# A change to a kernel

A Trainium2 kernel in raw Bass. Each change is traced through the code before it is run; then its result is given, and at the end why.

## The inputs

From the reference program:

~~~python
kernel_name = 'mk_xattn_ffn_d2_seqx_r8_b5cb1b'
~~~

The reference program's inputs, by name, type and shape:

~~~text
x: float32 [4, 512, 128]
ctx_1024: float32 [4, 77, 128]
mask_Bx1xSxS2_ik1: int32 [4, 1, 512, 77]
L0_xattn_W_q: float32 [128, 128]
L0_xattn_b_q: float32 [128]
L0_xattn_W_k: float32 [128, 128]
L0_xattn_b_k: float32 [128]
L0_xattn_W_v: float32 [128, 128]
L0_xattn_b_v: float32 [128]
L0_xattn_W_o: float32 [128, 128]
L0_xattn_b_o: float32 [128]
L0_ffn_ln1_g: float32 [128]
L0_ffn_ln1_b: float32 [128]
L0_ffn_ln2_g: float32 [128]
L0_ffn_ln2_b: float32 [128]
L0_ffn_wq: float32 [128, 128]
L0_ffn_bq: float32 [128]
L0_ffn_wk: float32 [128, 128]
L0_ffn_bk: float32 [128]
L0_ffn_wv: float32 [128, 128]
L0_ffn_bv: float32 [128]
L0_ffn_wo: float32 [128, 128]
L0_ffn_bo: float32 [128]
L0_ffn_gate_w: float32 [128, 8]
L0_ffn_gate_b: float32 [8]
L0_ffn_w1: float32 [8, 128, 512]
L0_ffn_b1: float32 [8, 512]
L0_ffn_w2: float32 [8, 512, 128]
L0_ffn_b2: float32 [8, 128]
L1_xattn_Wq: float32 [128, 128]
L1_xattn_bq: float32 [128]
L1_xattn_Wkv: float32 [128, 256]
L1_xattn_bkv: float32 [256]
L1_xattn_Wo: float32 [128, 128]
L1_xattn_bo: float32 [128]
L1_ffn_w_router: float32 [128]
L1_ffn_W1: float32 [128, 512]
L1_ffn_b1: float32 [512]
L1_ffn_W2: float32 [512, 128]
L1_ffn_b2: float32 [128]
~~~

## The kernel

This version passes the check below. Parts that the changes do not touch are left out, as marked.

~~~python
from contextlib import ExitStack
import concourse.bass as bass
from concourse import mybir
F32 = mybir.dt.float32
BF16 = mybir.dt.bfloat16
I32 = mybir.dt.int32
ALU = mybir.AluOpType
ACT = mybir.ActivationFunctionType
AX = mybir.AxisListType
B, S, D, SC = 4, 512, 128, 77
H = 16
DK = D // H
P = 128
NT = S // P
G, HG = 4, 4
W4 = HG * SC
RUNS = [(0, 103), (103, 103), (205, 103)]
RW = 103
NE, F = 8, 512
NF = F // P
TOPK = S // 2
EPS = 1e-5
CORNER = SC - 1
BIG = 2.0 ** 60
MOE_BIG = 2.0 ** 100
QSCALE = DK ** -0.5
PARTS0 = 80
SLOTS = 4
LEAD = 3
VW = DK + 1
VPAD = 32 - VW
HOT_ROWS = 104
ITEMS = NT + NE - 1
UNITS = (ITEMS + 1) // 2
W1_SLOTS = 3
W_NAMES = ["q0", "k0", "k2", "v0", "v2", "o0", "v1", "o1", "q2", "o2"]
N_FIRST = 5
C_NAMES = ["bq0", "bk0", "bq2", "bk2", "g1", "c1", "g2", "c2", "bv0", "bv2"]
SMALL = [("c", len(C_NAMES)), ("cq1", G), ("ck1", G), ("fb1", NF), ("halfneg", NT), ("cmask", HG), ("falling", NE),
         ("slot_of", NT), ("tends", NT - 1), ("inner", NE - 1), ("items", NT + NE - 3), ("packing", 3 * (NT + NE - 3))]
R_NAMES = ["bo0", "bv1", "bo1", "bo2", "fb2", "router"]
TAKES = {
    "load": "S", "ctx": "TA", "ctxk": "TV", "ctxv": "TV", "mask": "VTA", "stats": "VG", "norm": "V", "residual": "G",
    "base": "G", "bias": "TV", "z": "TA", "q": "TA", "max": "TVV", "aux": "VTA", "exp": "TAA", "pv": "T", "strips": "A",
    "heads": "TV", "o": "TA", "attn": "TV", "qp": "TA", "kp": "TA", "v": "TV", "max1": "TV", "rows": "TV",
    "exp1": "TA", "pv1": "T", "strips1": "A", "heads1": "TV", "logit": "TV", "cum": "TV", "place": "TVV", "sort": "TA", "hots": "TA",
# ... lines 47 to 49 left out
BANKS = {
    "ctx": (1, "A"), "bias": (1, "V"), "ctxk": (1, "V"), "ctxv": (2, "V"), "mask": (1, "A"), "z": (1, "A"), "q": (1, "A"),
    "max": (4, "V"), "aux": (1, "A"), "exp": (4, "A"), "heads": (2, "V"), "o": (1, "A"), "attn": (1, "V"),
    "qp": (1, "A"), "kp": (1, "A"), "v": (1, "V"), "max1": (2, "V"), "rows": (1, "V"), "exp1": (2, "A"),
    "heads1": (1, "V"), "logit": (1, "V"), "cum": (1, "V"), "place": (1, "V"),
    "sort": (1, "A"), "hots": (1, "A"), "moe": (1, "V"), "up": (2, "A"), "rank": (1, "V"), "fup": (2, "A"),
}
KEPT = {"pv": (2, "strips"), "pv1": (1, "strips1"), "down": (1, "ys"), "fdown": (1, "sum")}
EMPTIES = {"strips": "A", "strips1": "A", "ys": "A", "sum": "V"}
class Step:
    def __init__(self, b, kind, a=0, x=0, glued=False):
        self.b, self.kind, self.a, self.x = b, kind, a, x
        self.glued = glued
        self.p = b % 2
        self.count = {}
        self.banks = []
        self.freed = []
        self.slots = []
        self.slots_freed = []
def context_attention(add, a):
    for x in range(NT):
        add("max", a, x)
    add("aux", a)
    for x in range(3):
# ... lines 74 to 81 left out
def self_attention(add):
    units, per = G * NT * 2, NT * 2
    emitted = 0
    def take(n, glued=False):
        nonlocal emitted
        for k in range(n):
            if emitted == units:
                return
            add("max1", 1, emitted, glued=glued or k % 2 == 1)
            emitted += 1
            for g in range(G):
                if emitted == min(per * (g + 1) + LEAD - 1, units):
                    add("rows", 1, g)
# ... lines 95 to 107 left out
        if e == 6:
            add("kp", 1, 3)
        if e < units:
            add("exp1", 1, e, glued=emitted == units and e % 2 == 1)
            take(1, glued=True)
        k = e - 3
        if k >= 0 and k % 2 == 0 and k // 2 < G * NT:
            add("pv1", 1, k // 2)
            if (k // 2) % NT == NT - 1:
                add("strips1", 1, (k // 2) // NT)
        k = e - 5
        if k >= 0 and k % per == per - 2 and k // per < G:
            add("heads1", 1, k // per)
    add("o", 1)
    add("attn", 1)
def first_half(b):
    steps = []
    def add(kind, a=0, x=0, glued=False):
        steps.append(Step(b, kind, a, x, glued))
    if b < 2:
        add("load")
    add("stats", 0)
    add("ctx")
    add("mask")
    add("norm", 0)
    add("ctxk")
    add("z", 0)
    add("q", 0)
    add("ctxv")
    if b == 0:
        add("bias")
    add("residual", 0)
    context_attention(add, 0)
    add("stats", 1)
    add("norm", 1)
    add("stats", 2)
    add("norm", 2)
    add("residual", 1)
    add("z", 1)
    add("qp", 1, 0)
    add("kp", 1, 0)
    self_attention(add)
    return steps
def second_half(b):
    steps = []
    def add(kind, a=0, x=0, glued=False):
        steps.append(Step(b, kind, a, x, glued))
    add("stats", 3)
    add("norm", 3)
    add("base")
    if b + 2 < B:
        steps.append(Step(b + 2, "load"))
    add("z", 2)
    add("logit")
    add("cum")
    add("place")
    add("sort")
    add("hots")
    for u in range(UNITS + 1):
        if u < UNITS:
            add("up", 0, u)
        if u >= 1:
            add("down", 0, u - 1)
    add("ys")
    add("moe")
    add("stats", 4)
    add("norm", 4)
    add("residual", 2)
    add("z", 3)
    add("q", 2)
    context_attention(add, 2)
    add("stats", 5)
    add("norm", 5)
    add("z", 4)
    add("score")
    add("fup", 0, 0)
    add("rank")
    add("fup", 0, 1)
    add("sigmoid")
    add("fdown", 0, 0)
    add("fdown", 0, 1)
    add("sum")
    add("out")
    return steps
TURNS = [
    2, 1, 1, 1, 1, 2, 3, 2, 8, 2, 1, 3, 2, 1, 9, 1, 3, 1, 21, 1, 3, 1, 8, 1, 5, 3, 3, 1, 3, 1, 3, 1, 7, 1, 2, 2,
    3, 1, 3, 1, 2, 2, 4, 1, 5, 1, 2, 3, 1, 1, 3, 1, 1, 1, 1, 1, 1, 3, 4, 1, 2, 2, 1, 1, 1, 1, 1, 1, 1, 2, 5, 3,
    1, 1, 2, 3, 2, 1, 1, 6, 2, 1, 2, 2, 1, 2, 1, 7, 1, 1, 3, 2, 1, 2, 1, 2, 1, 8, 1, 6, 2, 5, 1, 2, 1, 1, 1, 4,
    1, 1, 2, 1, 1, 1, 2, 5, 2, 1, 1, 4, 3, 5, 1, 1, 1, 1, 3, 1, 1, 2, 1, 4, 2, 2, 1, 3, 1, 2, 1, 1, 1, 1, 1, 3,
    3, 2, 1, 2, 2, 4, 1, 1, 1, 5, 1, 1, 2, 2, 1, 2, 1, 4, 1, 1, 3, 5, 2, 1, 2, 1, 1, 1, 2, 1, 2, 1, 1, 1, 2, 2,
    1, 1, 1, 1, 3, 1, 1, 4, 2, 4, 2, 3, 2, 2, 3, 2, 2, 1, 1, 1, 2, 2, 1, 2, 5, 8, 3, 2, 1, 1, 1, 1, 1, 2, 2, 2,
    1, 2, 1, 2, 1, 2, 4, 1, 2, 5, 1, 1, 3, 2, 1, 3, 1, 2, 2, 3, 1, 2, 3, 4, 3, 1, 1, 2, 2, 1, 1, 1, 1, 1, 1, 3,
    1, 1, 1, 1, 6, 2, 1, 1, 2, 5, 2, 1, 3, 2, 1, 1, 1, 4, 2, 2, 1, 2, 1, 2, 1, 4, 1, 1, 1, 2, 2, 1, 3, 1, 1, 1,
    1, 1, 1, 2, 2, 2, 1, 1, 2, 3, 1, 1, 1, 1, 1, 1, 3, 1, 1, 4]
def whole_order():
    streams = [[], []]
    for b in range(B):
        for s in first_half(b) + second_half(b):
            if s.glued:
                streams[b % 2][-1].append(s)
            else:
                streams[b % 2].append([s])
    order = []
    for k, n in enumerate(TURNS):
        for group in streams[k % 2][:n]:
            order += group
        del streams[k % 2][:n]
    assert not streams[0] and not streams[1]
    return order
ORDER = whole_order()
NAMED = {}
for _s in ORDER:
    assert (_s.b, _s.kind, _s.a, _s.x) not in NAMED, (_s.b, _s.kind, _s.a, _s.x)
    NAMED[_s.b, _s.kind, _s.a, _s.x] = _s
def number_steps():
    seen = {}
    for s in ORDER:
        for e in TAKES[s.kind]:
            seen[s.p, e] = seen.get((s.p, e), 0) + 1
            s.count[e] = seen[s.p, e]
def place_banks():
    when = [-1] * 8
    emptied = [None] * 8
    kept = {}
    taken = set()
    def choose(n):
        if n == 1:
            free = [k for k in range(8) if k not in taken]
            return [min(free, key=lambda k: (when[k], k))]
        free = [k for k in range(0, 8, 2) if k not in taken and k + 1 not in taken]
        pairs = sorted(free, key=lambda k: (max(when[k], when[k + 1]), k))[:n // 2]
        return [k + j for k in pairs for j in range(2)]
    def last(ends):
        latest = {}
        for e, p, n in ends:
            latest[e, p] = max(n, latest.get((e, p), 0))
        return [(e, p, n) for (e, p), n in latest.items()]
    for i, s in enumerate(ORDER):
        if s.kind in BANKS:
            n, e = BANKS[s.kind]
            s.banks = choose(n)
            s.freed = last([emptied[k] for k in s.banks if emptied[k]])
            for j, k in enumerate(s.banks):
                early = TAKES[s.kind].count(e) - 1 - j // 2 if n == 4 else 0
                when[k], emptied[k] = i, (e, s.p, s.count[e] - early)
        elif s.kind in KEPT:
            n, until = KEPT[s.kind]
            if (s.b, until) not in kept:
                kept[s.b, until] = choose(n)
                s.freed = last([emptied[k] for k in kept[s.b, until] if emptied[k]])
                taken.update(kept[s.b, until])
            s.banks = kept[s.b, until]
        elif s.kind in EMPTIES:
            s.banks = kept.pop((s.b, s.kind))
            for k in s.banks:
                when[k], emptied[k] = i, (EMPTIES[s.kind], s.p, s.count[EMPTIES[s.kind]])
                taken.discard(k)
USES_SLOT = ("exp", "exp1", "up", "fup")
def consumer_of(s):
    if s.kind == "exp":
        return NAMED[s.b, "pv", s.a, s.x]
    if s.kind == "exp1":
        return NAMED[s.b, "pv1", 1, s.x // 2]
    return NAMED[s.b, "down" if s.kind == "up" else "fdown", 0, s.x]
def place_slots():
    for p in range(2):
        units = [s for s in ORDER if s.p == p and s.kind in USES_SLOT for _ in range(2 if s.kind == "exp" else 1)]
        for n, s in enumerate(units):
            s.slots.append(n % SLOTS)
            s.slots_freed.append(consumer_of(units[n - SLOTS]) if n >= SLOTS else None)
number_steps()
place_banks()
place_slots()
UPS = [s for s in ORDER if s.kind == "up"]
def step(b, kind, a=0, x=0):
    return NAMED[b, kind, a, x]
def nth(e, b, kind, a=0, x=0):
    return NAMED[b, kind, a, x].count[e]
def build(nc, t):
    ctx = ExitStack()
    def sb(name, shape, dt=F32):
        return ctx.enter_context(nc.sbuf_tensor(name, shape, dt))
    def sem(name):
        return ctx.enter_context(nc.semaphore(name))
    with ctx:
        w_sb = sb("w_sb", [P, len(W_NAMES), D])
        W = {n: w_sb[:, k, :] for k, n in enumerate(W_NAMES)}
# ... lines 295 to 300 left out
        C = {n: Z["c"][:, k:k + 1] for k, n in enumerate(C_NAMES)}
# ... lines 302 to 307 left out
        R = {n: r_sb[:, k, :] for k, n in enumerate(R_NAMES)}
        gate_w = sb("gate_w", [P, NE])
        gate_b = sb("gate_b", [P, NE])
        w1 = sb("w1", [P, W1_SLOTS, 2, F])
        w2 = sb("w2", [P, NE, NF, D])
        fw1 = sb("fw1", [P, F])
        fw2 = sb("fw2", [P, NF, D])
        ub = sb("ub", [P, NE, F], BF16)
        b2p = sb("b2p", [P, D], BF16)
        ident = sb("ident", [P, P])
        squares = sb("squares", [P, 3, P], BF16)
        identb, before, onesb = (squares[:, k, :] for k in range(3))
        lower = sb("lower", [P, P])
        iota = sb("iota", [P, S])
        vmask = sb("vmask", [RW, 3, D])
        dm = sb("dm", [RW, 3, 32])
        al0 = sb("al0", [P, G, W4], BF16)
        al2 = sb("al2", [P, G, W4], BF16)
        cslope = sb("cslope", [SC, G, W4])
        corner = sb("corner", [SC, P])
        ones3 = sb("ones3", [SC, P], BF16)
        class Batch:
            def __init__(self, p):
                def own(name, shape, dt=F32):
                    return sb(f"{name}_{p}", shape, dt)
                self.xa = own("xa", [P, NT, D])
                self.xb = own("xb", [P, NT, D])
                self.xc = own("xc", [P, NT, D])
                self.res = own("res", [P, NT, D])
                self.z = own("z", [P, NT, D])
                self.zT = own("zT", [P, S])
                self.stats = own("stats", [P, NT, 6])
                self.meanvar = own("meanvar", [P, NT, 2])
                self.vareps = own("vareps", [P, NT])
                self.rstd = own("rstd", [P, NT])
                self.ctx_in = own("ctx_in", [SC, D])
                self.ctxT = own("ctxT", [P, HG, SC])
                self.kb = [own("kb0", [P, HG, SC]), None, own("kb2", [P, HG, SC])]
                self.vb = [own("vb0", [RW, 3, D]), None, own("vb2", [RW, 3, D])]
                self.mask_in = own("mask_in", [P, NT, SC], I32)
                self.aux = [own("aux0", [P, NT, P], BF16), None, own("aux2", [P, NT, P], BF16)]
                self.auxT = own("auxT", [P, S], BF16)
                self.negmax = own("negmax", [P, NT, H])
                self.negrest = own("negrest", [P, NT, H])
                self.q1 = own("q1", [P, G, S])
                self.k1 = own("k1", [P, G, S])
                self.qT = self.q1[:, 0, :]
                self.strips2 = self.k1[:, 0:2, :]
                self.strips1 = own("strips1", [P, S])
                self.vx = own("vx", [P, NT, H * VW + VPAD])
                self.nm = own("nm", [P, 2, NT, P])
                self.probs = own("probs", [P, SLOTS, 2, S])
                self.rden = own("rden", [P, NT, H])
                self.logit = own("logit", [P, NT, NE])
                self.top = own("top", [P, NT])
                self.pick = own("pick", [P, NT, NE])
                self.hot4 = own("hot4", [P, NT, 4, 32], BF16)
                self.onehot = own("onehot", [P, NT, NE], BF16)
                self.past = own("past", [P, NT, NE], BF16)
                self.pos = own("pos", [P, NT])
                self.over = own("over", [P, NE - 1, NT - 1])
                self.steps = own("steps", [P, NE - 1])
                self.crossed = own("crossed", [P, ITEMS - 2, NE - 1])
                self.cell = own("cell", [P, 2, ITEMS - 2])
                self.packs = own("packs", [P, 3, ITEMS - 2])
                self.packed = own("packed", [P, 3])
                self.path = own("path", [P, 3], I32)
                self.place = self.q1
                self.placeT = self.k1
                self.placeb = self.q1.rearrange("p t s -> p (t s)").bitcast(BF16).rearrange(
                    "p (t s w) -> p t s w", t=NT, w=2)[:, :, :, 1]
                self.zsT = self.zT
                self.ys = self.xc
                self.hotT = self.auxT
                self.junk = self.strips1
                self.score = own("score", [P, NT])
                self.counts = own("counts", [P, NT, 3])
                self.rank = own("rank", [P, NT])
                self.esig = own("esig", [P, NT])
                self.weight = own("weight", [P, NT])
        sets = [Batch(0), Batch(1)]
        spare = sets[1].probs.rearrange("p s k n -> p (s k n)")
        b1x, b2x = spare[:, 0:F], spare[:, F:F + D]
        bpart = spare[:, 1024:1024 + 3 * F // 2].bitcast(BF16).rearrange("p (r f) -> p r f", f=F)
        b2part = spare[:, 2048:2048 + 3 * D // 2].bitcast(BF16).rearrange("p (r f) -> p r f", f=D)
        pairs = [ctx.enter_context(nc.psum_tensor(f"pair{k}", [P, 2, 512], F32)) for k in range(4)]
        def one(q, k=0):
            return pairs[q.banks[k] // 2][:, q.banks[k] % 2, :]
        def two(q, k=0):
            return pairs[q.banks[2 * k] // 2]
        pe_done, act_done, dve_done, pool_done = (
            [sem(f"{n}_done_{p}") for p in range(2)] for n in ("pe", "act", "dve", "pool"))
        done = {"T": pe_done, "A": act_done, "V": dve_done, "G": pool_done}
        x_loaded, ctx_loaded, mask_loaded, stored = (
            [sem(f"{n}_{p}") for p in range(2)] for n in ("x_loaded", "ctx_loaded", "mask_loaded", "stored"))
        w1_loaded = [sem(f"w1_loaded_{k}") for k in range(W1_SLOTS)]
        consts, consts_ctx, consts_self, consts_later, cleared, set_up, dve_set_up, b_loaded, pool_chain, pool_later = (
            sem(n) for n in ("consts", "consts_ctx", "consts_self", "consts_later", "cleared", "set_up", "dve_set_up", "b_loaded", "pool_chain",
                             "pool_later"))
        chain = sem("dve_chain")
        N_CONST, N_CTX, N_SELF, N_LATER = 3, 4, 3, 12
        ub_flat = ub[:].rearrange("p e f -> p (e f)")
        w2_flat = w2[:].rearrange("p e n d -> p (e n d)")
        def w1_count(n):
            return 16 * sum(min(2, ITEMS - 2 * UPS[k].x) for k in range(n % W1_SLOTS, n + 1, W1_SLOTS))
        def path_cells(path):
            cells = [(0, 0)]
            for i in range(1, ITEMS - 1):
                e = (path[0] >> (3 * (i - 1))) & 7 if i < 6 else (path[1] >> (3 * (i - 6))) & 7
                cells.append(((path[2] >> (2 * (i - 1))) & 3 if len(path) > 2 else None, e))
            return cells + [(NT - 1, NE - 1)]
        block = ctx.enter_context(nc.Block())
        @block.sync
        def _(sp):
            def constants_of_later_steps():
                sp.wait_ge(cleared, 1)
                for dst, name in [(gate_w, "gate_w"), (iota, "iota"), (fw1, "fw1"), (fw2, "fw2"), (al2, "al2"),
                                  (cslope, "cslope"), (corner, "corner"), (lower, "lower"), (ones3, "ones3")]:
                    sp.dma_start(dst[:], t[name]).then_inc(consts_later, 16)
                sp.dma_start(gate_b[:], t["gate_b"].partition_broadcast(P)).then_inc(consts_later, 16)
                for k in range(1, 4):
                    sp.dma_start(b1x[32 * k:32 * k + NE], t["b1"]).then_inc(b_loaded, 16)
                    sp.dma_start(b2x[32 * k:32 * k + NE], t["b2"]).then_inc(b_loaded, 16)
                for e in range(NE):
                    sp.dma_start(ub[0:NE, e, :], t["moe_big"][:, e, :]).then_inc(b_loaded, 16)
                for k in range(2):
                    sp.dma_start(w2[:, 4 * k:4 * k + 4], t["w2"][:, 4 * k:4 * k + 4]).then_inc(consts_later, 16)
            def load(b):
                v, p = sets[b % 2], b % 2
                if b >= 2:
                    sp.wait_ge(dve_done[p], nth("V", b - 2, "norm", 3))
                    sp.wait_ge(pool_done[p], nth("G", b - 2, "base"))
                    sp.wait_ge(pe_done[p], nth("T", b - 2, "ctx"))
                    sp.wait_ge(dve_done[p], nth("V", b - 2, "mask"))
                sp.dma_start(v.xa[:], t["x"][b].rearrange("(t p) d -> p t d", p=P)).then_inc(x_loaded[p], 16)
                sp.dma_start(v.ctx_in[:], t["ctx"][b]).then_inc(ctx_loaded[p], 16)
                sp.dma_start(v.mask_in[:], t["mask"][b].rearrange("e (t p) k -> p (e t) k", p=P))\
                    .then_inc(mask_loaded[p], 16)
            load(0)
            sp.dma_start(ident[:], t["ident"]).then_inc(consts, 16)
            sp.dma_start(vmask[:], t["vmask"]).then_inc(consts_ctx, 16)
            sp.dma_start(dm[:], t["dm"]).then_inc(consts_ctx, 16)
            sp.dma_start(r_sb[:], t["r"].partition_broadcast(P)).then_inc(consts_self, 16)
            load(1)
            constants_of_later_steps()
            cells = {}
            for q in ORDER:
                if q.kind == "load" and q.b >= 2:
                    load(q.b)
                elif q.kind == "up":
                    n = UPS.index(q)
                    if n >= W1_SLOTS:
                        last = UPS[n - W1_SLOTS]
                        sp.wait_ge(pe_done[last.p], nth("T", last.b, "up", 0, last.x))
                    for i in range(2 * q.x, min(2 * q.x + 2, ITEMS)):
                        if i == 1:
                            sp.wait_ge(dve_done[q.p], nth("V", q.b, "cum"))
                            cells[q.p] = path_cells([
                                sp.value_load(sets[q.p].path[0:1, k:k + 1], min_val=0, max_val=8 ** (5 - k) - 1)
                                for k in range(2)])
                        e = 0 if i == 0 else cells[q.p][i][1]
                        sp.dma_start(w1[:, n % W1_SLOTS, i % 2, :].unsqueeze(1),
                                     t["w1"].rearrange("e d f -> d e f")[:, bass.ds(e, 1), :])\
                            .then_inc(w1_loaded[n % W1_SLOTS], 16)
                elif q.kind == "out":
                    sp.wait_ge(dve_done[q.p], q.count["V"])
                    sp.dma_start(t["out"][q.b].rearrange("(t p) d -> p t d", p=P), sets[q.p].xc[:])\
                        .then_inc(stored[q.p], 16)
            for k in range(W1_SLOTS):
                sp.wait_ge(w1_loaded[k], w1_count(max(n for n in range(B * UNITS) if n % W1_SLOTS == k)))
            for p in range(2):
                sp.wait_ge(x_loaded[p], 32)
                sp.wait_ge(ctx_loaded[p], 32)
                sp.wait_ge(mask_loaded[p], 32)
                sp.wait_ge(stored[p], 32)
        @block.gpsimd
        def _(pool):
# ... lines 485 to 488 left out
            for v in sets:
                nc.gpsimd.memset(v.aux[0][:], 0.0)
                nc.gpsimd.memset(v.aux[2][:], 0.0).then_inc(pool_chain, 1)
                nc.gpsimd.memset(v.vx[:], 0.0).then_inc(pool_chain, 1)
                nc.gpsimd.memset(v.nm[:], 0.0)
                nc.gpsimd.memset(v.hot4[:], 0.0)
            pool.wait_ge(pool_chain, 4)
# ... lines 496 to 504 left out
                def link(ins):
                    nonlocal links
                    links += 1
                    ins.then_inc(pool_chain, 1)
                    pool.wait_ge(pool_chain, links)
# ... lines 510 to 616 left out
        def _(pe):
            pe.wait_ge(consts, 16 * N_CONST)
            pe.wait_ge(set_up, 1)
            def transposes(dst, src, eye, tiles=NT):
                for k in range(tiles):
                    ins = nc.tensor.transpose(dst[:, k * P:(k + 1) * P], src(k), eye)
                return ins
            def tokens(dst, x, weights, **group):
                for k in range(NT):
                    ins = nc.tensor.matmul(dst[:, k * P:(k + 1) * P], x[:, k * P:(k + 1) * P], weights,
                                           start=True, stop=True, skip_group_check=True)
                return ins
            cells = {}
            for q in ORDER:
# ... lines 631 to 674 left out
                elif q.kind == "v":
                    ins = tokens(one(q), v.zT, W["v1"])
                elif q.kind == "max":
                    if x == 0:
                        pe.wait_ge(act_done[q.p], nth("A", b, "q", a))
# ... lines 680 to 748 left out
                elif q.kind == "rows":
                    pe.wait_ge(dve_done[q.p], nth("V", b, "max1", 1, 2 * NT * (x + 1) - 1))
                    ins = transposes(one(q), lambda k: v.nm[:, x % 2, k, :], ident[:])
                elif q.kind == "exp1":
                    g, kt, cp = x // (2 * NT), x // 2 % NT, x % 2
# ... lines 754 to 800 left out
                                               start=k == 0, stop=k == NT - 1)
                    path = [pe.value_load(v.path[0:1, k:k + 1], min_val=0, max_val=[8 ** 5, 8 ** 4, 4 ** 9][k] - 1)
                            for k in range(3)]
                    cells[q.p] = path_cells(path)
                elif q.kind == "up":
                    if x == 0:
                        pe.wait_ge(pool_later, 3)
                        pe.wait_ge(act_done[q.p], nth("A", b, "hots"))
                    n = UPS.index(q)
                    pe.wait_ge(w1_loaded[n % W1_SLOTS], w1_count(n))
                    for i in range(2 * x, min(2 * x + 2, ITEMS)):
                        tile, e = cells[q.p][i]
                        dst = one(q, i % 2)
                        for f in range(NF):
                            cols = slice(f * P, (f + 1) * P)
                            nc.tensor.matmul(dst[:, cols],
                                             ub_flat[0:HOT_ROWS, bass.ds(e * F + f * P, P)],
                                             v.hotT[0:HOT_ROWS, bass.ds(tile * P, P)], start=f == 0, stop=False,
                                             skip_group_check=True)
                            ins = nc.tensor.matmul(dst[:, cols], w1[:, n % W1_SLOTS, i % 2, cols], v.zsT[:, bass.ds(tile * P, P)], start=False, stop=True,
                                                   skip_group_check=True)
                elif q.kind == "down":
                    pe.wait_ge(act_done[q.p], nth("A", b, "up", 0, x))
                    if x == 0:
                        for k in range(NT):
                            nc.tensor.matmul(one(q)[:, k * P:(k + 1) * P], v.hotT[0:HOT_ROWS, k * P:(k + 1) * P],
                                             b2p[0:HOT_ROWS], start=k == 0, stop=False, skip_group_check=True)
                    slot = step(b, "up", 0, x).slots[0]
                    for i in range(2 * x, min(2 * x + 2, ITEMS)):
                        tile, e = cells[q.p][i]
                        for f in range(NF):
                            ins = nc.tensor.matmul(one(q)[:, bass.ds(tile * P, P)],
                                                   v.probs[:, slot, i % 2, f * P:(f + 1) * P],
                                                   w2_flat[:, bass.ds(e * F + f * P, P)],
                                                   start=False, stop=False, skip_group_check=True)
                elif q.kind == "moe":
                    pe.wait_ge(act_done[q.p], nth("A", b, "ys"))
                    pe.wait_ge(dve_done[q.p], nth("V", b, "place"))
                    for k in range(NT):
                        for j in range(NT):
                            ins = nc.tensor.matmul(one(q)[:, k * P:(k + 1) * P], v.placeT[:, j, k * P:(k + 1) * P],
                                                   v.ys[:, j, :], start=j == 0, stop=j == NT - 1, skip_group_check=True)
                elif q.kind == "rank":
                    pe.wait_ge(dve_done[q.p], nth("V", b, "score"))
                    ins = transposes(one(q), lambda k: v.score[:, k:k + 1].to_broadcast([P, P]), ident[:])
                elif q.kind == "fup":
                    pe.wait_ge(act_done[q.p], nth("A", b, "z", 4))
                    for k in range(2):
                        f = 2 * x + k
                        ins = nc.tensor.matmul(one(q, k), fw1[:, f * P:(f + 1) * P], v.zT[:], start=True, stop=True)
                elif q.kind == "fdown":
                    pe.wait_ge(act_done[q.p], nth("A", b, "fup", 0, x))
                    slot = step(b, "fup", 0, x).slots[0]
                    for j in range(2):
                        for k in range(NT):
                            ins = nc.tensor.matmul(one(q)[:, k * P:(k + 1) * P],
                                                   v.probs[:, slot, j, k * P:(k + 1) * P], fw2[:, 2 * x + j],
                                                   start=(x == 0 and j == 0 and k == 0), stop=False,
                                                   skip_group_check=True)
                ins.then_inc(pe_done[q.p], 1)
        @block.vector
        def _(dve):
            links = [0]
            def link(ins):
                links[0] += 1
                ins.then_inc(chain, 1)
                dve.wait_ge(chain, links[0])
            dve.wait_ge(consts, 16 * N_CONST)
            dve.wait_ge(set_up, 1)
            nc.vector.tensor_scalar(qbias[:, 0:1], C["bq0"], QSCALE, None, ALU.mult)
            nc.vector.tensor_scalar(qbias[:, 1:2], C["bq2"], QSCALE, None, ALU.mult)
            nc.vector.tensor_scalar(qbias1[:], cq1, QSCALE, None, ALU.mult).then_inc(dve_set_up, 1)
            for q in ORDER:
                if "V" not in TAKES[q.kind]:
                    continue
                v, b, a, x = sets[q.p], q.b, q.a, q.x
                if "T" in TAKES[q.kind] and q.kind not in ("mask", "aux", "place"):
                    dve.wait_ge(pe_done[q.p], q.count["T"])
                if q.kind == "ctxk":
                    for k in range(2):
                        ins = nc.vector.scalar_tensor_tensor(
                            out=v.kb[2 * k][:], in0=one(q)[:, k * SC:(k + 1) * SC].unsqueeze(1).to_broadcast([P, HG, SC]),
                            scalar=C[f"bk{2 * k}"], in1=cmask.unsqueeze(2).to_broadcast([P, HG, SC]),
                            op0=ALU.add, op1=ALU.mult)
                elif q.kind == "bias":
                    for k in range(2):
                        ins = nc.vector.tensor_tensor(R[f"bo{2 * k}"], R[f"bo{2 * k}"], one(q)[:, k * D:(k + 1) * D],
                                                      ALU.add)
                elif q.kind == "ctxv":
                    for k in range(2):
                        ins = nc.vector.tensor_tensor(
                            v.vb[2 * k][:], one(q, k)[0:RW, 0:3 * D].rearrange("p (r d) -> p r d", d=D), vmask[:],
                            ALU.mult)
                elif q.kind == "mask":
                    dve.wait_ge(mask_loaded[q.p], 16 * (b // 2 + 1))
                    if b >= 2:
                        dve.wait_ge(pe_done[q.p], nth("T", b - 2, "aux", 0))
                    ins = nc.vector.tensor_scalar(v.aux[0][:, :, 0:SC], v.mask_in[:], 0, -BIG, ALU.is_equal, ALU.mult)
                elif q.kind == "stats":
                    xin = [v.xa, v.xb, v.xc, v.xa, v.xb, v.xc][a]
                    if a == 0:
                        dve.wait_ge(x_loaded[q.p], 16 * (b // 2 + 1))
                    elif a == 1:
                        dve.wait_ge(dve_done[q.p], nth("V", b, "attn", 0))
                    elif a == 2:
                        dve.wait_ge(dve_done[q.p], nth("V", b, "norm", 1))
                    elif a == 3:
                        dve.wait_ge(dve_done[q.p], nth("V", b, "attn", 1))
                    elif a == 4:
                        dve.wait_ge(dve_done[q.p], nth("V", b, "moe"))
                    else:
                        dve.wait_ge(dve_done[q.p], nth("V", b, "attn", 2))
                    for k in range(NT):
                        ins = nc.vector.bn_stats(v.stats[:, k, :], xin[:, k, :])
                    link(ins)
                    for k in range(NT):
                        ins = nc.vector.bn_aggr(v.meanvar[:, k, :], v.stats[:, k, :])
                    link(ins)
                    if a:
                        dve.wait_ge(pool_done[q.p], nth("G", b, "stats", a - 1))
                    elif b >= 2:
                        dve.wait_ge(pool_done[q.p], nth("G", b - 2, "stats", 5))
                    ins = nc.vector.tensor_scalar(v.vareps[:], v.meanvar[:, :, 1], EPS, None, ALU.add)
                elif q.kind == "norm":
                    xin = [v.xa, v.xb, v.xc, v.xa, v.xb, v.xc][a]
                    dst = v.xc if a == 1 else v.z
                    dve.wait_ge(pool_done[q.p], nth("G", b, "stats", a))
                    if a == 0 and b >= 2:
                        dve.wait_ge(pe_done[q.p], nth("T", b - 2, "z", 4))
                    elif a == 1 and b >= 2:
                        dve.wait_ge(stored[q.p], 16 * (b // 2))
                    elif a in (2, 3, 5):
                        dve.wait_ge(pe_done[q.p], nth("T", b, "o", [None, None, 0, 1, None, 2][a]))
                    elif a == 4:
                        dve.wait_ge(pe_done[q.p], nth("T", b, "z", 2))
                    for k in range(NT):
                        ins = nc.vector.tensor_scalar(dst[:, k, :], xin[:, k, :], v.meanvar[:, k, 0:1],
                                                      v.rstd[:, k:k + 1], ALU.subtract, ALU.mult)
                elif q.kind == "max":
                    for k in range(2):
                        ins = nc.vector.tensor_reduce(
                            v.negmax[:, x, 8 * k:8 * k + 8].rearrange("p (g c) -> p g c", c=HG),
                            two(q, k)[:, :, 0:W4].rearrange("p g (c k) -> p g c k", k=SC), AX.X, ALU.max, negate=True)
                        if k == 0:
                            ins.then_inc(dve_done[q.p], 1)
                elif q.kind == "rows":
                    ins = nc.vector.tensor_tensor(v.q1[:, x], v.q1[:, x], one(q), ALU.add)
                elif q.kind == "aux":
                    parts = v.aux[a][:, :, PARTS0:P].rearrange("p t (r h) -> p t r h", h=H)
                    dve.wait_ge(dve_done[q.p], nth("V", b, "max", a, NT - 1))
                    if a == 0:
                        dve.wait_ge(pe_done[q.p], nth("T", b, "mask"))
                    elif b >= 2:
                        dve.wait_ge(pe_done[q.p], nth("T", b - 2, "aux", a))
                    link(nc.vector.tensor_copy(parts[:, :, 0], v.negmax[:]))
                    link(nc.vector.tensor_tensor(v.negrest[:], v.negmax[:], parts[:, :, 0], ALU.subtract))
                    link(nc.vector.tensor_copy(parts[:, :, 1], v.negrest[:]))
                    ins = nc.vector.tensor_tensor(parts[:, :, 2], v.negrest[:], parts[:, :, 1], ALU.subtract)
                elif q.kind == "heads":
                    view = two(q)[:].rearrange("p k (t h d) -> p k t h d", t=NT, d=DK)
                    link(nc.vector.reciprocal(v.rden[:], view[:, 1, :, :, 0]))
                    ins = nc.vector.tensor_tensor(
                        v.z[:].rearrange("p t (h d) -> p t h d", d=DK), view[:, 0],
                        v.rden[:].unsqueeze(3).to_broadcast([P, NT, H, DK]), ALU.mult)
                elif q.kind == "heads1":
                    view = one(q).rearrange("p (t c j) -> p t c j", t=NT, j=32)
                    link(nc.vector.reciprocal(v.rden[:, :, 0:HG], view[:, :, :, DK]))
                    ins = nc.vector.tensor_tensor(
                        v.z[:].rearrange("p t (g c d) -> p t g c d", g=G, d=DK)[:, :, x],
                        view[:, :, :, 0:DK], v.rden[:, :, 0:HG].unsqueeze(3).to_broadcast([P, NT, HG, DK]), ALU.mult)
                elif q.kind == "attn":
# ... lines 972 to 981 left out
                elif q.kind == "max1":
                    g, qt, cp = x // (2 * NT), x // 2 % NT, x % 2
                    if qt == 0 and cp == 0:
                        if g >= 2:
                            dve.wait_ge(pe_done[q.p], nth("T", b, "rows", 1, g - 2))
                        elif b >= 2:
                            dve.wait_ge(pe_done[q.p], nth("T", b - 2, "rows", 1, g + 2))
                    heads = v.nm[:, g % 2, qt].rearrange("p (c j) -> p c j", j=32)
                    ins = nc.vector.tensor_reduce(heads[:, 2 * cp:2 * cp + 2, DK:DK + 1], two(q)[:], AX.X, ALU.max,
                                                  negate=True)
                elif q.kind == "logit":
                    dve.wait_ge(consts_later, 16 * N_LATER)
                    fall = falling.unsqueeze(1).to_broadcast([P, NT, NE])
                    link(nc.vector.tensor_tensor(v.logit[:], one(q)[:, 0:NT * NE].rearrange("p (t e) -> p t e", e=NE),
                                                 gate_b[:].unsqueeze(1).to_broadcast([P, NT, NE]), ALU.add))
                    link(nc.vector.tensor_reduce(v.top[:], v.logit[:], AX.X, ALU.max))
                    link(nc.vector.tensor_tensor(v.pick[:], v.logit[:], v.top[:].unsqueeze(2).to_broadcast([P, NT, NE]),
                                                 ALU.is_equal))
                    link(nc.vector.tensor_tensor(v.pick[:], v.pick[:], fall, ALU.mult))
                    link(nc.vector.tensor_reduce(v.top[:], v.pick[:], AX.X, ALU.max))
                    if b >= 2:
                        dve.wait_ge(pe_done[q.p], nth("T", b - 2, "hots"))
# ... lines 1004 to 1006 left out
                elif q.kind == "cum":
# ... lines 1008 to 1014 left out
                    link(nc.vector.tensor_tensor(
                        v.over[:], src[:, NT, 1:NE].unsqueeze(2).to_broadcast([P, NE - 1, NT - 1]),
                        tends.unsqueeze(1).to_broadcast([P, NE - 1, NT - 1]), ALU.is_ge))
                    nc.vector.tensor_reduce(v.pos[:], v.pick[:], AX.X, ALU.add)
                    link(nc.vector.tensor_reduce(v.steps[:], v.over[:], AX.X, ALU.add))
                    link(nc.vector.tensor_tensor(v.steps[:], v.steps[:], inner, ALU.add))
                    link(nc.vector.tensor_tensor(
                        v.crossed[:], v.steps[:].unsqueeze(1).to_broadcast([P, n, NE - 1]),
                        items.unsqueeze(2).to_broadcast([P, n, NE - 1]), ALU.is_lt))
                    link(nc.vector.tensor_reduce(v.cell[:, 0], v.crossed[:], AX.X, ALU.add))
                    nc.vector.tensor_tensor(v.packs[:, 0:2], v.cell[:, 0:1].to_broadcast([P, 2, n]), packing[:, 0:2],
                                            ALU.mult)
                    link(nc.vector.tensor_tensor(v.cell[:, 1], items, v.cell[:, 0], ALU.subtract))
                    link(nc.vector.tensor_tensor(v.packs[:, 2], v.cell[:, 1], packing[:, 2], ALU.mult))
                    link(nc.vector.tensor_reduce(v.packed[:], v.packs[:], AX.X, ALU.add))
                    ins = nc.vector.tensor_copy(v.path[:], v.packed[:])
                elif q.kind == "place":
# ... lines 1032 to 1040 left out
                elif q.kind == "score":
# ... lines 1042 to 1044 left out
                    link(nc.vector.tensor_tensor(v.junk[:].rearrange("p (t d) -> p t d", d=D), v.z[:],
                                                 R["router"].unsqueeze(1).to_broadcast([P, NT, D]), ALU.mult))
                    ins = nc.vector.tensor_reduce(v.score[:], v.junk[:].rearrange("p (t d) -> p t d", d=D), AX.X, ALU.add)
                elif q.kind == "rank":
                    src = one(q)
                    link(nc.vector.memset(v.counts[:], 0.0))
                    for k in range(NT):
# ... lines 1052 to 1057 left out
                        link(nc.vector.scalar_tensor_tensor(out=v.junk[:, 0:P], in0=src[:, k * P:(k + 1) * P],
                                                            scalar=own, in1=lower[:], op0=ALU.is_equal, op1=ALU.mult))
                        link(nc.vector.tensor_reduce(v.counts[:, k, 2:3], v.junk[:, 0:P], AX.X, ALU.add))
                    ins = nc.vector.tensor_reduce(v.rank[:], v.counts[:], AX.X, ALU.add)
                elif q.kind == "sum":
                    dve.wait_ge(act_done[q.p], nth("A", b, "sigmoid"))
# ... lines 1064 to 1080 left out
def shape_constants():
    import numpy as np
    bf = np.dtype("bfloat16")
    def parts(a):
        out, rest = [], a.astype(np.float32)
        for _ in range(3):
            p = rest.astype(bf)
            out.append(p)
            rest = rest - p.astype(np.float32)
        return out
    slope = np.array([2.0 ** (-8.0 * (h + 1) / H) for h in range(H)], np.float32)
    keys = np.arange(SC, dtype=np.float32)
# ... lines 1093 to 1117 left out
    across = lambda row: np.tile(np.asarray(row, np.float32), (P, 1))
# ... lines 1119 to 1128 left out
    squares = [np.eye(P), np.arange(P)[:, None] < np.arange(P)[None, :], np.ones((P, P))]
    return small, {
        "iota": across(np.arange(S)),
        "squares": np.stack(squares, 1).astype(bf),
# ... lines 1133 to 1143 left out
def kernel(**inputs):
# ... lines 1145 to 1150 left out
    def strips(m):
        out = np.zeros(m.shape[:-1] + (G, HG, 32), np.float32)
        out[..., 0:DK] = m.reshape(m.shape[:-1] + (G, HG, DK))
        return out.reshape(m.shape[:-1] + (G, P))
    w = [a[x0 + "W_q"].T, a[x0 + "W_k"].T, wkv[:, :D], a[x0 + "W_v"].T, wkv[:, D:], a[x0 + "W_o"].T,
         a[f0 + "wv"], a[f0 + "wo"], a[x1 + "Wq"], a[x1 + "Wo"]]
# ... lines 1157 to 1178 left out
    tensors = {k: nc.dram_tensor(f"in_{k}", v.shape, mybir.dt.from_np(v.dtype), kind="ExternalInput").ap()
               for k, v in arrays.items()}
    tensors["out"] = nc.dram_tensor("out_dram", (B, S, D), F32, kind="ExternalOutput").ap()
    build(nc, tensors)
    result = run_bass_kernel_spmd(nc, [{f"in_{k}": v for k, v in arrays.items()}], core_ids=[0])
    return result.results[0]["out_dram"]
~~~

## The check

Each version is built for the chip and then run in the instruction-level simulator with its race detector on. The run must end, and the outputs must be finite and agree with the reference within bounds. A version can fail by a data race, a semaphore race, a deadlock, NaN or inf, wrong values, a read of memory that it has not written, or a refusal by the build. The simulator fills memory that was never written with NaN and refuses most reads of bytes that still belong to an earlier tile.

## Change 1, to the kernel above

~~~diff
--- before.py
+++ after.py
@@ -393,6 +393,8 @@
         pairs = [ctx.enter_context(nc.psum_tensor(f"pair{k}", [P, 2, 512], F32)) for k in range(4)]
         def one(q, k=0):
             return pairs[q.banks[k] // 2][:, q.banks[k] % 2, :]
+        def two_(q):
+            return pairs[q.banks[0] // 2]
         def two(q, k=0):
             return pairs[q.banks[2 * k] // 2]
         pe_done, act_done, dve_done, pool_done = (
@@ -883,6 +885,8 @@
                             scalar=C[f"bk{2 * k}"], in1=cmask.unsqueeze(2).to_broadcast([P, HG, SC]),
                             op0=ALU.add, op1=ALU.mult)
                 elif q.kind == "bias":
+                    nc.vector.tensor_reduce(v.nm[:, 0:2, 0, 0:64].rearrange("p j (k r) -> p k j r", r=32)[:, :, :, 24:27],
+                                            two_(q)[:, :, 0:462].rearrange("p k (j c s) -> p k j c s", j=2, c=3), AX.X, ALU.max, negate=True)
                     for k in range(2):
                         ins = nc.vector.tensor_tensor(R[f"bo{2 * k}"], R[f"bo{2 * k}"], one(q)[:, k * D:(k + 1) * D],
                                                       ALU.add)
~~~

### Trace

1. Hunk 1: adds `two_(q)`, returning `pairs[q.banks[0] // 2]`, the whole two-bank PSUM tensor [P, 2, 512] that holds the step's first bank. Hunk 2: in DVE's `bias`, before the two `tensor_tensor` adds, a `tensor_reduce` (max, negated) reads columns 0:462 of both banks and writes `v.nm`, both halves, tile 0. No semaphore or count changes.

2. Shapes. Input: 462 = 2·3·77, so the view is [P, 2, 2, 3, 77], reduced over the last axis. Output: `v.nm[:, 0:2, 0, 0:64]` is [P, 2, 64], rearranged to [P, k=2, j=2, 32], then 24:27 gives [P, 2, 2, 3]. The shapes agree. Four free dims beside the partition: the Trainium skill's SBUF page gives an operand one start address plus a 4-D layout of step/count pairs, so four free dims fit. There is one PSUM input, fp32, and an fp32 SBUF output; legal for VectorE.

3. Which banks? `bias` is `(1, "V")`, so it owns one bank, while `two_` reads two. TURNS 2,1,1,1,1,2,3,2,8 give ORDER: load0(0), stats0(1), load1(2), ctx0(3), stats1(4), mask0(5), ctx1(6), mask1(7), norm0(8), ctxk0(9), z0(10), norm1(11), ctxk1(12), q0(13), ctxv0(14), bias(15). By `min(free, key=lambda k: (when[k], k))`: ctx0 takes bank 0, mask0 1, ctx1 2, mask1 3, ctxk0 4, z0 5, ctxk1 6, q0 7. ctxv0 takes the oldest pair, (0, 1), max 5. bias then takes bank 2 (when 6). Hence `two_` is pair 1: banks 2 and 3, and bank 3 is mask1's.

4. Does the read of bank 3 race with mask1's PE write? DVE waits `pe_done[q.p]` at bias's T count. PE handles mask1 before bias, and matmuls complete in program order by the Trainium skill's PSUM page, so that write has landed.

5. Does ACT still read bank 3 for mask1? ACT's mask1 comes before its z0 in ORDER. q0's matmul needs `zT` from z0; its wait stands in left-out lines. If that wait is on ACT's z0, then ScalarE's strict FIFO puts mask1's copy before q0, and therefore before bias on PE. A collision is not shown by the printed lines.

6. Can a later step overwrite banks 2 and 3 under the reduce? max x=0 takes pairs (4, 5) and (6, 7), with ages 10 and 13; max x=1 takes (0, 1) and (2, 3). Its `freed` for bank 2 is `("V", 0, bias count)`, attached to bias's last DVE instruction, which follows the reduce in the strict FIFO. That closes the write-after-read for bank 3 as well, provided the unseen PE code waits on `freed`.

7. Were all the bytes read ever written? The adds show bias's matmul output: `one(q)[:, k * D:(k + 1) * D]` for k = 0, 1, columns 0:256 of bank 2. The only earlier holder of bank 2 is ctx1, whose product is `ctxT` [P, 4, 77], at most 308 columns by its destination and 77 for one transpose of `ctx_in` [77, 128]. Columns 308 to 461 therefore have no visible writer. The reduce covers them: for k=0, j=1, c runs over columns 231:308, 308:385 and 385:462, so c=1 and c=2 read words with no such writer.

8. Bank 3 has had mask1 only. Its result is for `auxT` [P, 512] in BF16; a transpose of bf16 data writes bf16, 1 KiB, which is fp32 columns 0:256. The PE lines are left out, so the extent there is unconfirmed. Bank 2 alone suffices for the finding.

9. Would the value matter otherwise? `nm` columns 24:27 and 56:59 are outside `max1`'s DK = 8 column of each 32 strip, so they are never overwritten. `rows` transposes them and adds them into `q1`. NaN would thus spread, although the unwritten read precedes it.

10. Nm's own order: the pool memsets run before `pool.wait_ge(pool_chain, 4)`, and DVE waits `set_up`; its increment is in left-out lines. PE's first read, in `rows`, waits on later `max1` DVE counts.

11. Weighing: the read of bank 2 columns 308:462 at the first and only `bias` step happens on every schedule, with no earlier writer in the bank history. It comes ahead of any NaN reaching `q1`; a collision on bank 3 is merely possible. The forecast is a read of never-written PSUM, with NaN spread as the next candidate.

Verdict before the run: it reads memory that it has not written, or goes out of bounds (chance of passing: 5 in 100).

### Result

The version read memory that it had not written, or went out of bounds.

~~~text
RuntimeError: Attempt to read data for psum tensor pair1 (id: 2) accessed memory that's partially uninitialized
~~~

## Trying a fix

Step 7 found this fault: the message's `pair1` is the tensor of banks 2 and 3, and its partially uninitialized part includes bank 2 beyond column 307. A repair can read only the 256 columns that `bias` fills in its own bank.

~~~diff
--- before.py
+++ after.py
@@ -887,5 +887,6 @@
                 elif q.kind == "bias":
                     nc.vector.tensor_reduce(v.nm[:, 0:2, 0, 0:64].rearrange("p j (k r) -> p k j r", r=32)[:, :, :, 24:27],
-                                            two_(q)[:, :, 0:462].rearrange("p k (j c s) -> p k j c s", j=2, c=3), AX.X, ALU.max, negate=True)
+                                            two_(q)[:, q.banks[0] % 2, 0:2 * D].rearrange("p (k d) -> p k d", d=D)[:, :, 0:126].rearrange(
+                                                "p k (j c s) -> p k j c s", j=2, c=3), AX.X, ALU.max, negate=True)
                     for k in range(2):
                         ins = nc.vector.tensor_tensor(R[f"bo{2 * k}"], R[f"bo{2 * k}"], one(q)[:, k * D:(k + 1) * D],
~~~

The reduce keeps its [P, 2, 2, 3] result but takes 126 columns of each 128-column product that the adds also read, after the same PE wait. It no longer touches mask1's bank. The values are finite, and `rows` adds them to padding rows of `q1`, where `k1` is likely zero. The remaining risks are that padding and the order of the write to `nm` after Pool's memset, which rests on left-out lines; both look small. Chance of passing: 84 in 100.

The patched version passed the check.

The run confirms that the narrowed reduce reads only written words and that finite values in `nm` do no harm to the outputs in the simulator; the patched version was not run on a chip. The patch cures the fault. It gives up the second bank and reduces 21 columns at a time instead of 77. "beyond column 307" rests on left-out PE lines, and the zero padding of `k1`, which the try calls likely, rests on left-out lines too.

## Why change 1 failed

A VectorE read may cover only words that an earlier write has filled. The rule comes from the check, and a step's bank allotment does not widen what its matmuls wrote. Before the change, the adds in `bias` took only `k * D:(k + 1) * D` for two k, inside the step's one bank.

On a chip the PSUM page says old data persists, or 0.0 in a fresh process. The value reaches `nm` columns 24:27 and 56:59 and, by `rows`, `q1`. Harm depends on what `k1` holds there; not fully printed, and not run, so it is unclear.

The trace in hindsight. Step 7 decided it, resting on step 3. The bank replay and the column ranges both hold on a recount.

Steps 5, 6, 7, 8 and 10 rested on left-out lines and mostly said so. The failing run settles that the build accepted the operand shapes of step 2. It settles neither the `mask` extent of step 8 nor a collision on bank 3. The NaN spread of step 9 was not seen: the failing run stopped at the read, and the patched version writes the same columns of `nm` with finite values and passes, without reading bank 3.

To carry over. When an added PSUM read reaches beyond the words that its step wrote, replay the bank allocator to find which banks it covers, then compare the columns read with those that the step itself and the earlier holders of each bank wrote.
